# A change to a kernel

A Trainium2 kernel in Tile for eight cores. Each change is traced through the code before it is run; then its result is given, and at the end why.

## The inputs

From the reference program:

~~~python
kernel_name = 'mk_hybrid_d1_jaxref_r8_85569f'
~~~

The reference program's inputs, by name, type and shape, before any split over the cores:

~~~text
L0_attn_a_hidden_states: bfloat16 [2, 1024, 512]
L0_attn_a_Wq: bfloat16 [512, 512]
L0_attn_a_Wc: bfloat16 [512, 64]
L0_attn_a_Wk: bfloat16 [64, 512]
L0_attn_a_Wv: bfloat16 [64, 512]
L0_attn_a_Wo: bfloat16 [512, 512]
L0_attn_b_w_attn: bfloat16 [512, 1536]
L0_attn_b_b_attn: bfloat16 [1536]
L0_attn_b_w_proj: bfloat16 [512, 512]
L0_attn_b_b_proj: bfloat16 [512]
L0_ffn_lora_A: bfloat16 [8, 16, 512]
L0_ffn_lora_B: bfloat16 [8, 512, 16]
L0_ffn_W: bfloat16 [512, 512]
L0_ffn_bias: bfloat16 [512]
L0_ffn_lora_weights: bfloat16 [8]
~~~

## The kernel

This version passes the check below. Lines that stand in the diff are not repeated here, as marked.

~~~python
import math
import ml_dtypes
import numpy as np
import concourse.bass as bass
import concourse.tile as tile
from concourse import mybir
from concourse.libnrt import PhysicalAddress, get_dma_mask_from_physical, logical_to_physical_core_id
BF = mybir.dt.bfloat16
F32 = mybir.dt.float32
HF = mybir.dt.float16
ALU = mybir.AluOpType
ACTF = mybir.ActivationFunctionType
POOL = mybir.EngineType.Pool
NODE = 128
# ... lines 15 to 20 stand in the diff
    return logical_to_physical_core_id(lg, par, trn_type="TRN2")
def _engines(ps, dsts, per):
    taken, out = 0, []
    for pd in dsts:
        free = get_dma_mask_from_physical(ps, pd) & ~taken
        mine = [e for e in range(16) if free >> e & 1][:per]
        assert len(mine) == per, (ps, pd, hex(free))
        m = sum(1 << e for e in mine)
        taken |= m
        out.append(m)
    return out
def _bf(a):
    return np.asarray(a, np.float32).astype(ml_dtypes.bfloat16)
def _tables():
    pos = np.arange(1024, dtype=np.float32)
    inv = (1.0 / np.float32(10000.0) ** (np.arange(0, 16, 2, dtype=np.float32) / np.float32(16))).astype(np.float32)
    fr = inv[:, None] * pos[None, :]
    cos16 = np.cos(np.concatenate([fr, fr], 0)).astype(np.float32)
    sin16 = np.sin(np.concatenate([fr, fr], 0)).astype(np.float32)
    sin16[:8] *= -1.0
    cos = np.tile(cos16, (8, 1))
    sin = np.tile(sin16, (8, 1))
    base = np.float32(2 ** (-2 ** (-(math.log2(32) - 3))))
    slopes = (base ** np.arange(1, 33, dtype=np.float32)).astype(np.float32)
    s16 = slopes * np.float32(16)
# ... lines 46 to 74 stand in the diff
        self.i = {k.replace("L0_", ""): v for k, v in ins.items()}
    def sb(self, shape, dt, name):
        return self.pool.tile(shape, dt, name=name)
    def ms(self, shape, dt):
# ... lines 79 to 117 stand in the diff
        self.wo = sb([128, 4, 512], BF, "wo")
        self.wp = sb([128, 4, 512], BF, "wp")
        self.w = sb([128, 4, 512], BF, "w")
        self.la = sb([128, 512], BF, "la")
        self.lb = sb([128, 4, 8, 16], BF, "lb")
# ... lines 123 to 134 stand in the diff
            S.dma_start(out=self.lb[:, o], in_=I["ffn_lora_B"][:, 128 * o:128 * o + 128, :].rearrange("n p r -> p n r"))
# ... lines 136 to 154 stand in the diff
        ident = self.ident if dt == BF else self.ident_h[:]
        for k in range(4):
            nc.tensor.transpose(ps[:, k, :], xn[:, 128 * k:128 * k + 128], ident)
        if eng == "act":
            nc.scalar.copy(out=dst, in_=ps[:])
        else:
            nc.vector.tensor_copy(out=dst, in_=ps[:])
    def ln_pre(self, h):
        nc = self.nc
        st = self.wk_pool.tile([128, 4, 6], F32, name="st", tag="st")
        mv = self.wk_pool.tile([128, 4, 2], F32, name="mv", tag="mv")
        rs = self.wk_pool.tile([128, 4], F32, name="rs", tag="rs")
        for half in range(2):
            for j in (2 * half, 2 * half + 1):
# ... lines 169 to 212 stand in the diff
            self.nc.vector.tensor_scalar(out=self.kza[:, i, 512 * h:512 * h + 512], in0=self.kc_a[h][:], scalar1=self.hm[:, i:i + 1],
                                         scalar2=None, op0=ALU.mult)
    def v_a(self, h):
        nc = self.nc
        ps = self.ms([128, 4, 128], F32)
# ... lines 218 to 235 stand in the diff
        self.weff = self.sb([128, 4, 512], BF, "weff")
        lw32 = self.sb([128, 1], F32, "lw32")
        nc.vector.tensor_scalar(out=lw32[:], in0=self.lw[:], scalar1=2.0, scalar2=None, op0=ALU.mult)
        ps = self.ms([128, 512], BF)
# ... lines 240 to 282 stand in the diff
        sc = u["sc"] = self.sc()
        n = 128 * (u["t0"] + u["nt"] - u["qs"])
        u["n"], u["W"] = n, 128 * u["nt"]
        flat = sc[:].rearrange("p a b -> p (a b)")
        for i, h in enumerate(u["hs"]):
# ... lines 288 to 322 stand in the diff
        if u["last"]:
            self.norm(u)
    def norm(self, u):
        nc = self.nc
# ... lines 327 to 333 stand in the diff
        nc.vector.tensor_tensor(out=dst, in0=pv[:, :, 0:16].rearrange("p (j h) d -> p j h d", h=nh),
                                in1=rc.rearrange("p (j h o) -> p j h o", h=nh, o=1).broadcast_to([128, nt, nh, 16]), op=ALU.mult)
    def att_out(self, ph, c):
        nc = self.nc
        t0, nt = CHUNKS[c]
        ps = self.ms([128, 4, 128], BF)
        for j in range(nt):
            nc.tensor.transpose(ps[:, j, :], self.at[ph][:, t0 + j].rearrange("p h d -> p (h d)"), self.ident)
        nc.vector.tensor_copy(out=self.atT[ph][:, t0:t0 + nt, :], in_=ps[:, 0:nt, :])
        self.send_tiles(ph, c)
    def arms(self):
        for arm in self.tc.SwitchCoreId([POOL], n=4 * NODE):
            r = arm.logical % 8
            base = (arm.logical - r) % NODE
            par = arm.node_id_4 & 1
            yield arm, r, [_phys(base + j, par) for j in range(8)]
    def tr(self, src, dst, pd, m, sem):
        pa = PhysicalAddress.from_phys(pd)
        return bass.RemoteDMATransfer(dma_engine_mask=m, src=src, dst=bass.Dst(dst, rid=pa.rid, pnc=pa.pnc, write_sem=sem.sem))
    def send_tiles(self, ph, c):
        t0, nt = CHUNKS[c]
        sem, recv = self.sem[ph][c], self.a2[ph][c]
        for arm, r, ps in self.arms():
            own = [ps[r // 4 * 4 + (t0 + j) % 4] for j in range(nt)]
            ms = _engines(arm.pa.phys, own, 16 // nt)
            self.cc.remote_dma_fused([self.tr(self.atT[ph][:, t0 + j, :], recv[:, r % 4, :], own[j], ms[j], sem) for j in range(nt)])
            if r % 4 in [(t0 + j) % 4 for j in range(nt)]:
                self.cc.wait_inc(sem, 4 * (16 // nt), acquire=[recv[:]])
    def send_ln(self, c):
        t0, nt = CHUNKS[c]
        sem = self.sem["g"][c]
        for arm, r, ps in self.arms():
            if r % 4 in [(t0 + j) % 4 for j in range(nt)]:
                dst = [ps[r // 4 * 4 + j] for j in range(4)]
                ms = _engines(arm.pa.phys, dst, 4)
                t = 4 * (t0 // 4) + r % 4
                self.cc.remote_dma_fused([self.tr(self.l2o[c][:], self.l2[c][:, t - t0], dst[j], ms[j], sem) for j in range(4)])
        self.cc.wait_inc(sem, 4 * nt, acquire=[self.l2[c][:]])
    def send_out(self, c):
        t0, nt = CHUNKS[c]
        sem = self.sem["o"][c]
        recv = self.fin[c]
        for arm, r, ps in self.arms():
            if r % 4 in [(t0 + j) % 4 for j in range(nt)]:
                m = _engines(arm.pa.phys, [ps[0]], 8)
                j = r % 4 - t0 % 4
                self.cc.remote_dma_fused([self.tr(self.x4[c][:], recv[:, r // 4, j], ps[0], m[0], sem)])
            if r == 0:
                self.cc.wait_inc(sem, 2 * nt * 8, acquire=[recv[:]])
    def store(self, c):
        t0, nt = CHUNKS[c]
        for b in range(2):
            self.nc.sync.dma_start(out=self.out[b, 128 * t0:128 * (t0 + nt), :].rearrange("(t p) d -> p t d", p=128),
                                   in_=self.fin[c][:, b])
    def ln_tile(self, x, name):
        nc = self.nc
        st = self.wk_pool.tile([128, 6], F32, name="st1", tag="st1")
        mv = self.wk_pool.tile([128, 2], F32, name="mv1", tag="mv1")
        rs = self.wk_pool.tile([128, 1], F32, name="rs1", tag="rs1")
        nc.vector.bn_stats(out=st[:], in_=x[:])
        nc.vector.bn_aggr(out=mv[:], in_=st[:])
        nc.vector.tensor_scalar(out=mv[:, 1:2], in0=mv[:, 1:2], scalar1=EPS, scalar2=None, op0=ALU.add)
        nc.gpsimd.tensor_tensor(out=rs[:], in0=mv[:, 1:2], in1=self.mhalf[:], op=ALU.pow)
# ... lines 397 to 431 stand in the diff
        n = 128 * nt
# ... lines 433 to 477 stand in the diff
            tc.sbuf_pool(name="sb", bufs=1) as self.pool,
            tc.sbuf_pool(name="wkp", bufs=2) as self.wk_pool,
            tc.tile_pool(name="ps", bufs=1, space=bass.MemoryType.PSUM) as self.psum,
        ):
# ... lines 482 to 488 stand in the diff
            self.qa = sb([128, 1024], HF, "qa")
            self.kza = sb([128, 8, 1024], HF, "kza")
            self.va = sb([128, 8, 8, 17], BF, "va")
            self.vb = sb([128, 8, 8, 17], BF, "vb")
            self.qb = sb([128, 2, 1024], BF, "qb")
            self.kzb = sb([128, 8, 1024], BF, "kzb")
            self.kc_a = {}
            self.at = {p: sb([128, 8, 8, 16], BF, "at" + p) for p in "ab"}
            self.atT = {p: sb([128, 8, 128], BF, "atT" + p) for p in "ab"}
            self.a2 = {p: [sb([128, 4, 128], BF, f"a2{p}{c}") for c in range(3)] for p in "ab"}
            self.l2o = [sb([128, 4, 128], BF, f"l2o{c}") for c in range(3)]
            self.l2 = [sb([128, nt, 4, 128], BF, f"l2_{c}") for c, (_, nt) in enumerate(CHUNKS)]
            self.x2 = [sb([128, 512], F32, f"x2_{c}") for c in range(3)]
            self.x4 = [sb([128, 512], BF, f"x4_{c}") for c in range(3)]
# ... lines 503 to 518 stand in the diff
                self.sem = {"a": s[0:3], "b": s[3:6], "g": s[6:9], "o": s[9:12]}
# ... lines 520 to 597 stand in the diff
    Kern(tc, ins, outs).run()
~~~

## The check

Each version is built for the chip and then run in the instruction-level simulator with its race detector on. The run must end, and the outputs must be finite and agree with the reference within bounds. A version can fail by a data race, a semaphore race, a deadlock, NaN or inf, wrong values, a read of memory that it has not written, or a refusal by the build. The simulator fills memory that was never written with NaN and refuses most reads of bytes that still belong to an earlier tile. Tile gives a tile its slot at its first write; tiles of one tag take their slots in the order in which the code first writes them, while other ready work may be reordered; a deadlock over slots is found when the kernel is built.

## Change 1, to the kernel above

~~~diff
--- before.py
+++ after.py
@@ -15,6 +15,7 @@
 EPS = 1e-5
 CHUNKS = [(0, 4), (4, 2), (6, 2)]
 SHIFT_A = 60.0
+RATE = 1.1
 def input_shard_spec():
     return {}
 def _phys(lg, par):
@@ -46,29 +47,21 @@
     s1 = _bf(s16).astype(np.float32)
     s2 = _bf(s16 - s1).astype(np.float32)
     ph, pl = np.floor(pos / 32) * 32, pos % 32
-    augq = np.zeros((4, 128, 2, 1024), np.float32)
-    augk = np.zeros((4, 128, 2, 1024), np.float32)
+    qrow = np.stack([np.ones_like(pos)] * 3 + [ph, pl, ph, pl, np.zeros_like(pos)])
+    krow = np.zeros((4, 8, 8, 1024), np.float32)
     for g in range(4):
-        for grp in range(2):
-            for i in range(4):
-                h = 8 * g + 4 * grp + i
-                r = 32 * i + 16
-                for j, s in enumerate((s1[h], s2[h])):
-                    augq[g, r + 2 * j:r + 2 * j + 2, grp] = s
-                    augk[g, r + 2 * j, grp], augk[g, r + 2 * j + 1, grp] = ph, pl
-                    augq[g, r + 4 + 2 * j, grp], augq[g, r + 5 + 2 * j, grp] = ph, pl
-                    augk[g, r + 4 + 2 * j:r + 6 + 2 * j, grp] = -s
-    ident = np.eye(128, dtype=np.float32)
-    neg = np.where(np.arange(128)[:, None] > np.arange(128)[None, :], -1e30, 0.0)
-    row0 = np.zeros((128, 512), np.float32)
-    row0[0] = 1.0
-    cb = np.concatenate([ident, neg, row0], 1)
-    hm = np.zeros((128, 12), np.float32)
+        for i in range(8):
+            h = 8 * g + i
+            t = (s1[h].astype(np.float64) + s2[h].astype(np.float64)) * pos
+            for j in range(3):
+                krow[g, j, i] = _bf(t).astype(np.float32)
+                t = t - krow[g, j, i]
+            krow[g, 3:5, i] = -s1[h]
+            krow[g, 5:7, i] = -s2[h]
+    hm = np.zeros((128, 8), np.float32)
     for h in range(8):
         hm[16 * h:16 * h + 16, h] = 1.0
-    for i in range(4):
-        hm[32 * i:32 * i + 32, 8 + i] = 1.0
-    return cos, sin, _bf(augq), _bf(augk), _bf(cb), hm
+    return cos.astype(np.float16), sin.astype(np.float16), _bf(qrow), _bf(krow), _bf(np.eye(128)), hm
 class Kern:
     def __init__(self, tc, ins, outs):
         self.tc, self.nc, self.ins, self.out = tc, tc.nc, ins, outs[0]
@@ -79,39 +72,43 @@
         return self.psum.tile(shape, dt, name="ms", tag="ms", bufs=2)
     def load(self):
         nc, I = self.nc, self.i
-        cos, sin, augq, augk, cb, hm = _tables()
+        cos, sin, qrow, krow, ident, hm = _tables()
         t = {n: nc.inline_tensor(a, name="tb_" + n) for n, a in
-             dict(cos=cos, sin=sin, augq=augq, augk=augk, cb=cb, hm=hm).items()}
+             dict(cos=cos, sin=sin, qrow=qrow, krow=krow, ident=ident, hm=hm).items()}
         sb = self.sb
-        pid = nc.sync.partition_id()
-        g, b = pid % 4, pid // 4
-        xr = I["attn_a_hidden_states"][:, :, :].rearrange("b (t p) d -> p (b t) d", p=128)
+        S, A = nc.sync, nc.scalar
         self.xt = sb([128, 8, 512], BF, "xt")
-        self.cb = sb([128, 768], BF, "cb")
-        self.hm = sb([128, 12], F32, "hm")
+        self.id_t = sb([128, 128], BF, "ident")
+        self.hm = sb([128, 8], F32, "hm")
         self.wq = sb([128, 4, 128], BF, "wq")
         self.wqr = sb([128, 4, 8, 2, 8], BF, "wqr")
         self.wc = sb([128, 4, 128], BF, "wc")
         self.wk = sb([128, 128], BF, "wk")
         self.wkr = sb([128, 8, 2, 8], BF, "wkr")
         self.wv = sb([128, 128], BF, "wv")
-        self.cos = sb([128, 1024], F32, "cos")
-        self.sin = sb([128, 1024], F32, "sin")
-        nc.vector.memset(self.wc[:], 0.0)
-        nc.vector.memset(self.wk[:], 0.0)
-        nc.vector.memset(self.wv[:], 0.0)
-        S, A = nc.sync, nc.scalar
-        A.dma_start(out=self.cb[:], in_=t["cb"][:, :])
+        self.cos = sb([128, 1024], HF, "cos")
+        self.sin = sb([128, 1024], HF, "sin")
+        self.ident = self.id_t[:]
+        for w in (self.wc, self.wk, self.wv):
+            nc.vector.memset(w[:], 0.0)
+        for grp in range(2):
+            lo = 64 * (1 - grp)
+            nc.gpsimd.memset(self.qb[lo:lo + 64, grp, :], 0.0)
+            nc.gpsimd.memset(self.kzb[lo:lo + 64, 4 * grp:4 * grp + 4, :].rearrange("p a c -> p (a c)"), 0.0)
+        A.dma_start(out=self.id_t[:], in_=t["ident"][:, :])
         A.dma_start(out=self.wc[:, :, 0:64], in_=I["attn_a_Wc"][:, :].rearrange("(k p) c -> p k c", p=128))
-        A.dma_start(out=self.hm[:], in_=t["hm"][:, :])
         A.dma_start(out=self.cos[:], in_=t["cos"][:, :])
         A.dma_start(out=self.sin[:], in_=t["sin"][:, :])
+        A.dma_start(out=self.hm[:], in_=t["hm"][:, :])
+        pid = S.partition_id()
+        g, b = pid % 4, pid // 4
+        xr = I["attn_a_hidden_states"][:, :, :].rearrange("b (t p) d -> p (b t) d", p=128)
+        cols = bass.ds(g * 128, 128)
         for i in range(2):
             S.dma_start(out=self.xt[:, 2 * i:2 * i + 2, :], in_=xr[:, bass.ds(b * 8 + 2 * i, 2), :])
-        cols = bass.ds(g * 128, 128)
         S.dma_start(out=self.wk[0:64, :], in_=I["attn_a_Wk"][:, cols])
+        S.dma_start(out=self.wq[:], in_=I["attn_a_Wq"][:, cols].rearrange("(k p) c -> p k c", p=128))
         S.dma_start(out=self.wv[0:64, :], in_=I["attn_a_Wv"][:, cols])
-        S.dma_start(out=self.wq[:], in_=I["attn_a_Wq"][:, cols].rearrange("(k p) c -> p k c", p=128))
         for i in range(2, 4):
             S.dma_start(out=self.xt[:, 2 * i:2 * i + 2, :], in_=xr[:, bass.ds(b * 8 + 2 * i, 2), :])
         self.xo = sb([128, 2, 512], BF, "xo")
@@ -123,12 +120,8 @@
         self.lw = sb([128, 1], BF, "lw")
         self.br = sb([128, 2, 512], BF, "br")
         self.wat = sb([128, 4, 3, 128], BF, "wat")
-        self.bat = sb([1, 3, 128], BF, "bat")
-        self.augq = sb([128, 2, 1024], BF, "augq")
-        self.augk = sb([128, 2, 1024], BF, "augk")
-        nc.gpsimd.memset(self.br[:], 0.0)
-        for s in range(2):
-            S.dma_start(out=self.xo[:, s:s + 1, :], in_=xr[:, bass.ds(b * 8 + 4 * s + g, 1), :])
+        self.bqk = sb([128, 2], BF, "bqk")
+        self.bv = sb([128, 128], BF, "bv")
         S.dma_start(out=self.w[:], in_=I["ffn_W"][:, :].rearrange("(o p) d -> p o d", p=128))
         S.dma_start(out=self.la[:], in_=I["ffn_lora_A"][:, :, :].rearrange("n r d -> (n r) d"))
         for o in range(4):
@@ -136,19 +129,33 @@
         for n in range(8):
             S.dma_start(out=self.lw[16 * n:16 * n + 16, :],
                         in_=I["ffn_lora_weights"][n:n + 1].rearrange("(a b) -> a b", b=1).broadcast_to([16, 1]))
-        S.dma_start(out=self.br[0:1, 0, :], in_=I["ffn_bias"][:].rearrange("(a d) -> a d", a=1))
-        S.dma_start(out=self.br[0:1, 1, :], in_=I["attn_b_b_proj"][:].rearrange("(a d) -> a d", a=1))
+        for s in range(2):
+            S.dma_start(out=self.xo[:, s:s + 1, :], in_=xr[:, bass.ds(b * 8 + 4 * s + g, 1), :])
         S.dma_start(out=self.wo[:], in_=I["attn_a_Wo"][:, :].rearrange("(k p) c -> p k c", p=128))
+        S.dma_start(out=self.br[:, 0, :], in_=I["ffn_bias"][:].rearrange("(a d) -> a d", a=1).broadcast_to([128, 512]))
+        S.dma_start(out=self.br[:, 1, :], in_=I["attn_b_b_proj"][:].rearrange("(a d) -> a d", a=1).broadcast_to([128, 512]))
         war = I["attn_b_w_attn"][:, :].rearrange("(k p) (s c) -> p k s c", p=128, s=3)
-        for s in range(3):
+        for s in (1, 0, 2):
             S.dma_start(out=self.wat[:, :, s, :], in_=war[:, :, s, cols])
-        S.dma_start(out=self.bat[:], in_=I["attn_b_b_attn"][:].rearrange("(a s c) -> a s c", a=1, s=3)[:, :, cols])
-        S.dma_start(out=self.augq[:], in_=t["augq"][bass.ds(g, 1), :, :, :].rearrange("o p a c -> (o p) a c"))
-        S.dma_start(out=self.augk[:], in_=t["augk"][bass.ds(g, 1), :, :, :].rearrange("o p a c -> (o p) a c"))
+        ba = I["attn_b_b_attn"][:].rearrange("(s c o) -> s c o", s=3, o=1)
+        for s in range(2):
+            S.dma_start(out=self.bqk[:, s:s + 1], in_=ba[s, cols, :])
+        S.dma_start(out=self.bv[:], in_=I["attn_b_b_attn"][:].rearrange("(s a c) -> s a c", s=3, a=1)[2, :, cols].broadcast_to([128, 128]))
+        for grp in range(2):
+            lo = 64 * (1 - grp)
+            S.dma_start(out=self.qb[lo:lo + 8, grp, :], in_=t["qrow"][:, :])
+            S.dma_start(out=self.kzb[lo:lo + 8, 4 * grp:4 * grp + 4, :],
+                        in_=t["krow"][bass.ds(g, 1), :, 4 * grp:4 * grp + 4, :].rearrange("o p a c -> (o p) a c"))
         S.dma_start(out=self.wp[:], in_=I["attn_b_w_proj"][:, :].rearrange("(k p) c -> p k c", p=128))
-        self.ident = self.cb[:, 0:128]
-        self.neg = self.cb[:, 128:256]
-        self.row0 = self.cb[:, 256:768]
+    def clear(self):
+        G = self.nc.gpsimd
+        G.memset(self.va[:].rearrange("p a b c -> p (a b) c")[:, :, 16:17], 1.0)
+        G.memset(self.vb[:].rearrange("p a b c -> p (a b) c")[:, :, 16:17], 1.0)
+        for c in (1, 2):
+            G.memset(self.a2["a"][c][:], 0.0)
+            G.memset(self.a2["b"][c][:], 0.0)
+        for f in self.fin:
+            G.memset(f[:].rearrange("p a b c -> p (a b c)"), 0.0)
     def transpose_out(self, xn, dst, eng, dt=BF):
         nc = self.nc
         ps = self.ms([128, 4, 128], dt)
@@ -169,44 +176,64 @@
                 nc.vector.bn_stats(out=st[:, j, :], in_=self.xt[:, 4 * h + j, :])
                 nc.vector.bn_aggr(out=mv[:, j, :], in_=st[:, j, :])
             sl = slice(2 * half, 2 * half + 2)
-            nc.scalar.activation(out=rs[:, sl], in_=mv[:, sl, 1], func=ACTF.Ln, bias=self.eps[:])
-            nc.scalar.activation(out=rs[:, sl], in_=rs[:, sl], func=ACTF.Exp, scale=-0.5)
+            if h == 0:
+                nc.scalar.activation(out=rs[:, sl], in_=mv[:, sl, 1], func=ACTF.Ln, bias=self.eps[:])
+                nc.scalar.activation(out=rs[:, sl], in_=rs[:, sl], func=ACTF.Exp, scale=-0.5)
+            else:
+                nc.vector.tensor_scalar(out=rs[:, sl], in0=mv[:, sl, 1], scalar1=EPS, scalar2=None, op0=ALU.add)
+                nc.gpsimd.tensor_tensor(out=rs[:, sl], in0=rs[:, sl], in1=self.mhalf[:].broadcast_to([128, 2]), op=ALU.pow)
+        yield 2
         for j in range(4):
             xn = self.wk_pool.tile([128, 512], HF, name="xn", tag="xn")
             nc.vector.tensor_scalar(out=xn[:], in0=self.xt[:, 4 * h + j, :], scalar1=mv[:, j, 0:1], scalar2=rs[:, j:j + 1],
                                     op0=ALU.subtract, op1=ALU.mult)
             t = 4 * h + j
-            self.transpose_out(xn, self.lnT[:, :, 128 * t:128 * t + 128], "act", HF)
+            self.transpose_out(xn, self.lnT[:, :, 128 * t:128 * t + 128], "act" if h == 0 else "dve", HF)
+            yield 1
+    def evac(self, out, in_, h):
+        if h == 0:
+            self.nc.scalar.copy(out=out, in_=in_)
+        else:
+            self.nc.vector.tensor_copy(out=out, in_=in_)
     def lat(self, h):
         nc = self.nc
         ps = self.ms([128, 512], F32)
         for k in range(4):
             nc.tensor.matmul(ps[:], lhsT=self.wc[:, k, :], rhs=self.lnT[:, k, 512 * h:512 * h + 512], start=k == 0, stop=k == 3)
-        nc.scalar.copy(out=self.latT[:, 512 * h:512 * h + 512], in_=ps[:])
-    def rope(self, ps, dst, h):
+            if k < 3:
+                yield 0
+        self.evac(self.latT[:, 512 * h:512 * h + 512], ps[:], h)
+        yield 2
+    def rope(self, get, dst, h):
         nc = self.nc
         sl = slice(512 * h, 512 * h + 512)
-        t1 = self.wk_pool.tile([128, 512], F32, name="t1", tag="t1")
-        t2 = self.wk_pool.tile([128, 512], F32, name="t2", tag="t2")
-        nc.vector.tensor_tensor(out=t1[:], in0=ps[:, 0, :], in1=self.cos[:, sl], op=ALU.mult)
-        nc.vector.tensor_tensor(out=t2[:], in0=ps[:, 1, :], in1=self.sin[:, sl], op=ALU.mult)
-        nc.vector.tensor_tensor(out=dst, in0=t1[:], in1=t2[:], op=ALU.add)
+        t = []
+        for v, tab in enumerate((self.cos, self.sin)):
+            ps = self.ms([128, 512], F32)
+            for _ in get(v, ps):
+                yield 0
+            x = self.wk_pool.tile([128, 512], F32, name=f"t{v}", tag=f"t{v}")
+            nc.vector.tensor_tensor(out=x[:], in0=ps[:], in1=tab[:, sl], op=ALU.mult)
+            t.append(x)
+            yield 1
+        nc.vector.tensor_tensor(out=dst, in0=t[0][:], in1=t[1][:], op=ALU.add)
     def q_a(self, h):
         nc = self.nc
-        ps = self.sc()
-        for v, w in enumerate((self.wq, self.wqr)):
+        def get(v, ps):
             for k in range(4):
-                nc.tensor.matmul(ps[:, v, :], lhsT=(w[:, k, :] if v == 0 else w[:, k].rearrange("p a b c -> p (a b c)")),
-                                 rhs=self.lnT[:, k, 512 * h:512 * h + 512], start=k == 0, stop=k == 3)
-        self.rope(ps, self.qa[:, 512 * h:512 * h + 512], h)
+                w = self.wq[:, k, :] if v == 0 else self.wqr[:, k].rearrange("p a b c -> p (a b c)")
+                nc.tensor.matmul(ps[:], lhsT=w, rhs=self.lnT[:, k, 512 * h:512 * h + 512], start=k == 0, stop=k == 3)
+                if k < 3:
+                    yield
+        yield from self.rope(get, self.qa[:, 512 * h:512 * h + 512], h)
     def k_a(self, h):
         nc = self.nc
-        ps = self.sc()
-        nc.tensor.matmul(ps[:, 0, :], lhsT=self.wk[:], rhs=self.latT[:, 512 * h:512 * h + 512], start=True, stop=True)
-        nc.tensor.matmul(ps[:, 1, :], lhsT=self.wkr[:].rearrange("p a b c -> p (a b c)"),
-                         rhs=self.latT[:, 512 * h:512 * h + 512], start=True, stop=True)
+        def get(v, ps):
+            w = self.wk[:] if v == 0 else self.wkr[:].rearrange("p a b c -> p (a b c)")
+            nc.tensor.matmul(ps[:], lhsT=w, rhs=self.latT[:, 512 * h:512 * h + 512], start=True, stop=True)
+            return ()
         kc = self.wk_pool.tile([128, 512], HF, name="kc", tag="kc", bufs=2)
-        self.rope(ps, kc[:], h)
+        yield from self.rope(get, kc[:], h)
         self.kc_a[h] = kc
     def kz_a(self, h, hs):
         for i in hs:
@@ -218,18 +245,18 @@
         for j in range(4):
             t = 4 * h + j
             nc.tensor.matmul(ps[:, j, :], lhsT=self.latT[:, 128 * t:128 * t + 128], rhs=self.wv[:], start=True, stop=True)
-        nc.vector.tensor_copy(out=self.va[:, 4 * h:4 * h + 4, :, 0:16], in_=ps[:].rearrange("p t (h d) -> p t h d", h=8))
+        self.evac(self.va[:, 4 * h:4 * h + 4, :, 0:16], ps[:].rearrange("p t (h d) -> p t h d", h=8), h)
+        yield 1
     def prep_early(self):
         nc = self.nc
         self.ident_h = self.sb([128, 128], HF, "identh")
-        nc.vector.tensor_copy(out=self.ident_h[:], in_=self.ident)
+        nc.scalar.copy(out=self.ident_h[:], in_=self.ident)
         for half in range(2):
-            nc.vector.tensor_copy(out=self.wkr[:, :, half, :],
+            nc.gpsimd.tensor_copy(out=self.wkr[:, :, half, :],
                                   in_=self.wk[:].rearrange("p (h s d) -> p h s d", h=8, s=2)[:, :, 1 - half, :])
         for half in range(2):
-            for k in range(4):
-                nc.vector.tensor_copy(out=self.wqr[:, k, :, half, :],
-                                      in_=self.wq[:, k, :].rearrange("p (h s d) -> p h s d", h=8, s=2)[:, :, 1 - half, :])
+            nc.gpsimd.tensor_copy(out=self.wqr[:, :, :, half, :],
+                                  in_=self.wq[:].rearrange("p k (h s d) -> p k h s d", h=8, s=2)[:, :, :, 1 - half, :])
     def prep_lora(self):
         nc = self.nc
         self.lbT = self.sb([128, 512], BF, "lbT")
@@ -240,43 +267,36 @@
         for o in range(4):
             nc.tensor.transpose(ps[:, 128 * o:128 * o + 128], self.lb[:, o].rearrange("p n r -> p (n r)"), self.ident)
         nc.vector.tensor_scalar(out=self.lbT[:], in0=ps[:], scalar1=lw32[:], scalar2=None, op0=ALU.mult)
-    def prep_weff(self, d):
-        nc = self.nc
-        ps = self.ms([128, 512], F32)
-        nc.tensor.matmul(ps[:], lhsT=self.la[:, 128 * d:128 * d + 128], rhs=self.lbT[:], start=True, stop=False, skip_group_check=True)
-        for o in range(4):
-            nc.tensor.matmul(ps[:, 128 * o:128 * o + 128], lhsT=self.w[:, o, 128 * d:128 * d + 128], rhs=self.ident,
-                             start=False, stop=o == 3, skip_group_check=True)
-        nc.vector.tensor_copy(out=self.weff[:, d, :], in_=ps[:])
-    def prep_b(self):
-        nc = self.nc
-        self.wqk = self.sb([128, 4, 2, 2, 4, 32], BF, "wqk")
-        self.bqk = self.sb([128, 2, 2, 4, 32], BF, "bqk")
-        self.bv = self.sb([128, 128], BF, "bv")
-        nc.gpsimd.memset(self.wqk[:].rearrange("p a b c d e -> p (a b c d e)"), 0.0)
-        nc.gpsimd.memset(self.bqk[:].rearrange("p b c d e -> p (b c d e)"), 0.0)
-        nc.gpsimd.memset(self.bv[:], 0.0)
-    def prep_b2(self):
-        nc = self.nc
-        for s in range(2):
-            for k in range(4):
-                nc.gpsimd.tensor_copy(out=self.wqk[:, k, s, :, :, 0:16].rearrange("p g h d -> p (g h) d"),
-                                      in_=self.wat[:, k, s, :].rearrange("p (h d) -> p h d", h=8))
-            nc.gpsimd.tensor_copy(out=self.bqk[0:1, s, :, :, 0:16].rearrange("p g h d -> p (g h) d"),
-                                  in_=self.bat[:, s, :].rearrange("p (h d) -> p h d", h=8))
-        nc.gpsimd.tensor_copy(out=self.bv[0:1, :], in_=self.bat[:, 2, :])
+        self.bqk32 = self.sb([128, 2], F32, "bqk32")
+        nc.vector.tensor_copy(out=self.bqk32[:], in_=self.bqk[:])
+        yield 1
+        for d in range(4):
+            ps = self.ms([128, 512], F32)
+            nc.tensor.matmul(ps[:], lhsT=self.la[:, 128 * d:128 * d + 128], rhs=self.lbT[:], start=True, stop=False, skip_group_check=True)
+            yield 0
+            for o in range(4):
+                nc.tensor.matmul(ps[:, 128 * o:128 * o + 128], lhsT=self.w[:, o, 128 * d:128 * d + 128], rhs=self.ident,
+                                 start=False, stop=o == 3, skip_group_check=True)
+            nc.vector.tensor_copy(out=self.weff[:, d, :], in_=ps[:])
+            yield 1
     def sc(self):
         return self.psum.tile([128, 2, 512], F32, name="sc", tag="sc", bufs=2)
     def units(self, ph):
         us = []
         for c, (t0, nt) in enumerate(CHUNKS):
             nh = 8 // nt
-            for hg in range(8 // nh):
-                kts = range(8 if ph == "a" else t0 + nt)
-                for kt in kts:
-                    qs = t0 if ph == "a" else max(t0, kt)
-                    us.append(dict(ph=ph, c=c, t0=t0, nt=nt, nh=nh, hg=hg, hs=range(hg * nh, hg * nh + nh), kt=kt, qs=qs,
-                                   first=kt == 0, last=kt == kts[-1]))
+            nhg = 8 // nh
+            last = 7 if ph == "a" else t0 + nt - 1
+            order = [(hg, kt) for hg in range(nhg) for kt in range(last + 1)]
+            if ph == "a" and c == 0:
+                order = [(hg, kt) for half in range(2) for hg in range(nhg) for kt in range(4 * half, 4 * half + 4)]
+            for hg, kt in order:
+                qs = t0 if ph == "a" else max(t0, kt)
+                pair = ph == "a" and c == 0
+                us.append(dict(ph=ph, c=c, t0=t0, nt=nt, nh=nh, hg=hg, hs=range(hg * nh, hg * nh + nh), kt=kt, qs=qs,
+                               bank=(ph, c, hg // 2 if pair else hg), off=136 * (hg % 2) if pair else 0,
+                               first=kt == 0 and not (pair and hg % 2), last=kt == last,
+                               end=kt == last and hg == nhg - 1, begin=kt == 0 and hg == 0))
         return us
     def S(self, u):
         nc = self.nc
@@ -288,35 +308,34 @@
             o = flat[:, i * u["W"]:i * u["W"] + n]
             kt = slice(128 * u["kt"], 128 * u["kt"] + 128)
             q = slice(128 * u["qs"], 128 * u["qs"] + n)
-            if u["ph"] == "a":
-                nc.tensor.matmul(o, lhsT=self.kza[:, h, kt], rhs=self.qa[:, q], start=True, stop=True, skip_group_check=True)
-            else:
-                diag = u["kt"] >= u["t0"]
-                nc.tensor.matmul(o, lhsT=self.kzb[:, h, kt], rhs=self.qb[:, h // 4, q], start=True, stop=not diag, skip_group_check=True)
-                if diag:
-                    nc.tensor.matmul(o[:, 0:128], lhsT=self.ident, rhs=self.neg, start=False, stop=True, skip_group_check=True)
+            kz, qq = (self.kza, self.qa[:, q]) if u["ph"] == "a" else (self.kzb, self.qb[:, h // 4, q])
+            nc.tensor.matmul(o, lhsT=kz[:, h, kt], rhs=qq, start=True, stop=True, skip_group_check=True)
     def E(self, u):
         nc = self.nc
         n, W, nh = u["n"], u["W"], u["nh"]
-        p = u["p"] = self.wk_pool.tile([128, 1024], BF, name="pt", tag="pt", bufs=3)
+        p = u["p"] = self.wk_pool.tile([128, 1024], BF, name="pt", tag="pt", bufs=4)
         src = u["sc"][:].rearrange("p a b -> p (a b)").rearrange("p (h w) -> p h w", w=W)[:, :, 0:n]
         dst = p[:].rearrange("p (h w) -> p h w", w=W)[:, :, 0:n]
         if u["ph"] == "a":
-            nc.scalar.activation(out=dst, in_=src, func=ACTF.Exp, scale=0.25, bias=self.nshift[:])
+            nc.scalar.activation(out=dst, in_=src, func=ACTF.Exp, scale=0.25, bias=-SHIFT_A)
         else:
             nc.scalar.activation(out=dst, in_=src, func=ACTF.Exp, scale=1.0 / 16.0)
+            if u["kt"] >= u["t0"]:
+                d = dst[:, :, 0:128]
+                nc.gpsimd.affine_select(out=d, in_=d, pattern=[[0, nh], [1, 128]], compare_op=ALU.is_ge, fill=self.zero,
+                                        base=0, channel_multiplier=-1)
     def PV(self, u):
         nc = self.nc
-        key = (u["ph"], u["c"], u["hg"])
-        if u["first"]:
-            self.pv = self.psum.tile([128, 512], F32, name="pv", tag="pv", bufs=2)
+        first = u["first"]
+        if first:
+            self.pvs[u["bank"]] = self.psum.tile([128, 512], F32, name="pv", tag="pv", bufs=2)
+        pv = self.pvs[u["bank"]]
         v = self.va if u["ph"] == "a" else self.vb
         d = u["qs"] - u["t0"]
-        first = u["first"]
         for i, h in enumerate(u["hs"]):
             for j in range(d, u["nt"]):
-                idx = j * u["nh"] + i
-                nc.tensor.matmul(self.pv[:, 17 * idx:17 * idx + 17],
+                idx = u["off"] + 17 * (j * u["nh"] + i)
+                nc.tensor.matmul(pv[:, idx:idx + 17],
                                  lhsT=u["p"][:, i * u["W"] + 128 * (j - d):i * u["W"] + 128 * (j - d) + 128],
                                  rhs=v[:, u["kt"], h, :], start=first, stop=u["last"], skip_group_check=True)
                 first = False
@@ -327,7 +346,7 @@
         nt, nh = u["nt"], u["nh"]
         c0 = (64 if u["ph"] == "b" else 0) + 8 * u["t0"] + u["hg"] * 8
         rc = self.rc[:, c0:c0 + 8]
-        pv = self.pv[:, 0:136].rearrange("p (x e) -> p x e", e=17)
+        pv = self.pvs[u["bank"]][:, u["off"]:u["off"] + 136].rearrange("p (x e) -> p x e", e=17)
         nc.vector.reciprocal(out=rc, in_=pv[:, :, 16])
         at = self.at[u["ph"]]
         dst = at[:, u["t0"]:u["t0"] + nt, u["hg"] * nh:u["hg"] * nh + nh, :]
@@ -397,35 +416,43 @@
         xn = self.wk_pool.tile([128, 512], BF, name="xn1", tag="xn1")
         nc.vector.tensor_scalar(out=xn[:], in0=x[:], scalar1=mv[:, 0:1], scalar2=rs[:], op0=ALU.subtract, op1=ALU.mult)
         return xn
-    def lin(self, lhs, w, bias):
+    def lin(self, lhs, w):
         nc = self.nc
         ps = self.ms([128, 512], F32)
-        if bias is not None:
-            nc.tensor.matmul(ps[:], lhsT=self.row0[:, 0:128], rhs=bias, start=True, stop=False)
         for k in range(4):
-            nc.tensor.matmul(ps[:], lhsT=lhs(k), rhs=w[:, k, :], start=(k == 0 and bias is None), stop=k == 3)
+            nc.tensor.matmul(ps[:], lhsT=lhs(k), rhs=w[:, k, :], start=k == 0, stop=k == 3)
+            if k < 3:
+                yield 0
         return ps
+    def padd(self, x, which, name):
+        y = self.wk_pool.tile([128, 512], F32, name=name, tag=name, bufs=2)
+        self.nc.gpsimd.tensor_tensor(out=y[:], in0=x[:], in1=self.br[:, which, :], op=ALU.add)
+        return y
+    def ffn(self, xn, res, dst):
+        nc = self.nc
+        lT = self.wk_pool.tile([128, 4, 128], BF, name="lT", tag="lT")
+        self.transpose_out(xn, lT[:], "dve")
+        yield 1
+        ps = yield from self.lin(lambda k: lT[:, k, :], self.weff)
+        nc.vector.tensor_tensor(out=dst[:], in0=ps[:], in1=res[:], op=ALU.add)
     def mid(self, c):
         nc = self.nc
         slot = 0 if c == 0 else 1
-        ps = self.lin(lambda k: self.a2["a"][c][:, k, :], self.wo, None)
+        ps = yield from self.lin(lambda k: self.a2["a"][c][:, k, :], self.wo)
         x1 = self.wk_pool.tile([128, 512], F32, name="x1", tag="x1", bufs=2)
         nc.vector.tensor_tensor(out=x1[:], in0=ps[:], in1=self.xo[:, slot, :], op=ALU.add)
-        yield
         xn = self.ln_tile(x1, "m1")
-        yield
-        lT = self.wk_pool.tile([128, 4, 128], BF, name="lT", tag="lT")
-        self.transpose_out(xn, lT[:], "dve")
-        yield
-        ps = self.lin(lambda k: lT[:, k, :], self.weff, self.br[:, 0, :])
-        x2 = self.x2[c]
-        nc.vector.tensor_tensor(out=x2[:], in0=ps[:], in1=x1[:], op=ALU.add)
-        yield
+        x1b = self.padd(x1, 0, "x1b")
+        yield 3
+        x2 = self.wk_pool.tile([128, 512], F32, name="x2", tag="x2", bufs=2)
+        yield from self.ffn(xn, x1b, x2)
         xn = self.ln_tile(x2, "m2")
-        yield
+        self.nc.gpsimd.tensor_tensor(out=self.x2[c][:], in0=x2[:], in1=self.br[:, 1, :], op=ALU.add)
+        yield 3
         self.transpose_out(xn, self.l2o[c][:], "dve")
         self.send_ln(c)
-        yield
+        yield 4
+        yield from self.qkv(c)
     def qkv(self, c):
         nc = self.nc
         t0, nt = CHUNKS[c]
@@ -433,45 +460,44 @@
         sl = slice(128 * t0, 128 * t0 + n)
         l2 = self.l2[c]
         for s in (1, 0):
-            for grp in range(2):
-                ps = self.ms([128, 512], F32)
-                nc.tensor.matmul(ps[:, 0:n], lhsT=self.bqk[:, s, grp].rearrange("p h d -> p (h d)"), rhs=self.row0[:, 0:n],
-                                 start=True, stop=False)
-                for k in range(4):
-                    nc.tensor.matmul(ps[:, 0:n], lhsT=self.wqk[:, k, s, grp].rearrange("p h d -> p (h d)"), rhs=l2[:, :, k, :],
-                                     start=False, stop=k == 3)
-                if s == 0:
-                    nc.vector.tensor_tensor(out=self.qb[:, grp, sl], in0=ps[:, 0:n], in1=self.augq[:, grp, sl], op=ALU.add)
-                else:
-                    kc = self.wk_pool.tile([128, 512], BF, name="kcb", tag="kcb", bufs=2)
-                    nc.vector.tensor_tensor(out=kc[:, 0:n], in0=ps[:, 0:n], in1=self.augk[:, grp, sl], op=ALU.add)
-                    for i in range(4):
-                        nc.vector.tensor_scalar(out=self.kzb[:, 4 * grp + i, sl], in0=kc[:, 0:n], scalar1=self.hm[:, 8 + i:9 + i],
-                                                scalar2=None, op0=ALU.mult)
-                yield
+            ps = self.ms([128, 512], F32)
+            for k in range(4):
+                nc.tensor.matmul(ps[:, 0:n], lhsT=self.wat[:, k, s, :], rhs=l2[:, :, k, :], start=k == 0, stop=k == 3)
+                if k < 3 and (nt == 4 or k == 1):
+                    yield 0
+            if s == 0:
+                for grp in range(2):
+                    r = slice(64 * grp, 64 * grp + 64)
+                    nc.vector.tensor_scalar(out=self.qb[r, grp, sl], in0=ps[r, 0:n], scalar1=self.bqk32[r, 0:1], scalar2=None, op0=ALU.add)
+            else:
+                kc = self.wk_pool.tile([128, 512], BF, name="kcb", tag="kcb", bufs=2)
+                nc.vector.tensor_scalar(out=kc[:, 0:n], in0=ps[:, 0:n], scalar1=self.bqk32[:, 1:2], scalar2=None, op0=ALU.add)
+                for i in range(8):
+                    r = slice(64 * (i // 4), 64 * (i // 4) + 64)
+                    nc.vector.tensor_scalar(out=self.kzb[r, i, sl], in0=kc[r, 0:n], scalar1=self.hm[r, i:i + 1],
+                                            scalar2=None, op0=ALU.mult)
+            yield 1
         ps = self.ms([128, 4, 128], F32)
         for j in range(nt):
-            nc.tensor.matmul(ps[:, j, :], lhsT=self.row0[:, 0:128], rhs=self.bv[:], start=True, stop=False)
             for k in range(4):
-                nc.tensor.matmul(ps[:, j, :], lhsT=l2[:, j, k, :], rhs=self.wat[:, k, 2, :], start=False, stop=k == 3)
-        nc.vector.tensor_copy(out=self.vb[:, t0:t0 + nt, :, 0:16], in_=ps[:, 0:nt].rearrange("p t (h d) -> p t h d", h=8))
-        yield
+                nc.tensor.matmul(ps[:, j, :], lhsT=l2[:, j, k, :], rhs=self.wat[:, k, 2, :], start=k == 0, stop=k == 3)
+            if j < nt - 1:
+                yield 0
+        nc.vector.tensor_tensor(out=self.vb[:, t0:t0 + nt, :, 0:16], in0=ps[:, 0:nt].rearrange("p t (h d) -> p t h d", h=8),
+                                in1=self.bv[:].rearrange("p (o h d) -> p o h d", o=1, h=8).broadcast_to([128, nt, 8, 16]), op=ALU.add)
+        yield 1
     def tail(self, c):
         nc = self.nc
-        ps = self.lin(lambda k: self.a2["b"][c][:, k, :], self.wp, self.br[:, 1, :])
+        ps = yield from self.lin(lambda k: self.a2["b"][c][:, k, :], self.wp)
         x3 = self.wk_pool.tile([128, 512], F32, name="x3", tag="x3", bufs=2)
         nc.vector.tensor_tensor(out=x3[:], in0=ps[:], in1=self.x2[c][:], op=ALU.add)
-        yield
         xn = self.ln_tile(x3, "m3")
-        yield
-        lT = self.wk_pool.tile([128, 4, 128], BF, name="lT", tag="lT")
-        self.transpose_out(xn, lT[:], "dve")
-        yield
-        ps = self.lin(lambda k: lT[:, k, :], self.weff, self.br[:, 0, :])
-        nc.vector.tensor_tensor(out=self.x4[c][:], in0=ps[:], in1=x3[:], op=ALU.add)
+        x3b = self.padd(x3, 0, "x3b")
+        yield 3
+        yield from self.ffn(xn, x3b, self.x4[c])
         self.send_out(c)
         self.store(c)
-        yield
+        yield 1
     def run(self):
         tc, nc = self.tc, self.nc
         with (
@@ -482,7 +508,7 @@
             sb = self.sb
             self.eps = sb([128, 1], F32, "eps")
             self.mhalf = sb([128, 1], F32, "mhalf")
-            self.nshift = sb([128, 1], F32, "nshift")
+            self.pvs = {}
             self.rc = sb([128, 128], F32, "rc")
             self.lnT = sb([128, 4, 1024], HF, "lnT")
             self.latT = sb([128, 1024], HF, "latT")
@@ -503,16 +529,11 @@
             self.fin = [sb([128, 2, nt, 512], BF, f"fin{c}") for c, (_, nt) in enumerate(CHUNKS)]
             nc.vector.memset(self.eps[:], EPS)
             nc.vector.memset(self.mhalf[:], -0.5)
-            nc.vector.memset(self.nshift[:], -SHIFT_A)
+            nc.scalar.preload_act_table_set("natural_log_exp_and_others")
             self.load()
-            nc.gpsimd.memset(self.va[:].rearrange("p a b c -> p (a b) c")[:, :, 16:17], 1.0)
-            nc.gpsimd.memset(self.vb[:].rearrange("p a b c -> p (a b) c")[:, :, 16:17], 1.0)
-            for c in (1, 2):
-                nc.gpsimd.memset(self.a2["a"][c][:], 0.0)
-                nc.gpsimd.memset(self.a2["b"][c][:], 0.0)
-            for f in self.fin:
-                nc.gpsimd.memset(f[:].rearrange("p a b c -> p (a b c)"), 0.0)
-            self.prep_b()
+            self.prep_early()
+            self.clear()
+            self.zero = nc.gpsimd.to_reg(0.0)
             shared = [t[:] for p in "ab" for t in self.a2[p]] + [t[:] for t in self.l2] + [t[:] for t in self.fin]
             with tc.collective(replica_groups=[list(range(8))], shared_outs=shared, sems=12) as self.cc:
                 s = self.cc.sems
@@ -520,78 +541,79 @@
                 with tc.manual_schedule(engines={mybir.EngineType.PE, mybir.EngineType.Activation, mybir.EngineType.DVE}):
                     self.body()
     def body(self):
-        self.prep_early()
-        self.ln_pre(0)
-        self.lat(0)
-        self.k_a(0)
-        self.q_a(0)
+        for gen in (self.ln_pre(0), self.lat(0), self.k_a(0), self.q_a(0)):
+            for _ in gen:
+                pass
         self.kz_a(0, range(2))
-        self.v_a(0)
-        self.ln_pre(1)
-        self.lat(1)
-        self.k_a(1)
-        self.kz_a(1, range(2))
-        self.v_a(1)
-        def rest():
-            for i in range(2, 8):
-                self.kz_a(0, [i])
-                self.kz_a(1, [i])
-                yield
-            self.q_a(1)
-            yield
-            self.prep_lora()
-            yield
-            for d in range(4):
-                self.prep_weff(d)
-                yield
-            self.prep_b2()
-            yield
-        ua, ub = self.units("a"), self.units("b")
-        us = ua + ub
-        fill = {0: [(rest(), 1)]}
-        na = [0]
+        for _ in self.v_a(0):
+            pass
+        def half1():
+            self.kz_a(0, (2, 3))
+            yield from self.ln_pre(1)
+            self.kz_a(0, range(4, 8))
+            yield from self.lat(1)
+            yield from self.k_a(1)
+            self.kz_a(1, range(2))
+            yield from self.v_a(1)
+            for i in range(2, 8, 2):
+                self.kz_a(1, [i, i + 1])
+                yield 1
+            yield from self.q_a(1)
+            yield from self.prep_lora()
+        us = self.units("a") + self.units("b")
+        N = len(us)
+        end = {(u["ph"], u["c"]): k for k, u in enumerate(us) if u["end"]}
+        starts = {0: [half1()]}
+        mids = [self.mid(c) for c in range(3)]
         for c in range(3):
-            na.append(na[-1] + sum(1 for u in ua if u["c"] == c))
-        nb = [len(ua)]
-        for c in range(3):
-            nb.append(nb[-1] + sum(1 for u in ub if u["c"] == c))
-        for c in range(3):
-            fill.setdefault(na[c + 1] + 3, []).append((self.mid(c), 2 if c < 2 else 1))
-        qstart = {0: na[2] + 7, 1: na[3] + 7, 2: nb[1] + 5}
-        for c in range(3):
-            fill.setdefault(qstart[c], []).append((self.qkv(c), 1))
+            starts.setdefault(end["a", c] + 4, []).append(mids[c])
         for c in range(2):
-            fill.setdefault(nb[c + 1] + 4, []).append((self.tail(c), 2))
+            starts.setdefault(end["b", c] + 5, []).append(self.tail(c))
         active = []
-        N = len(us)
+        hold = None
+        credit = 0.0
+        def step(item, k):
+            nonlocal hold
+            r = next(item[0], None)
+            hold = item if r == 0 else None
+            if r is None:
+                active.remove(item)
+            elif r > 1:
+                item[1] = k + r
+            return r is not None
+        def finish(item, k):
+            while item in active and step(item, k):
+                pass
         self.S(us[0])
         self.S(us[1])
         for k, u in enumerate(us):
             self.E(u)
             if k + 2 < N:
                 nxt = us[k + 2]
-                if nxt["ph"] == "b" and nxt["first"] and nxt["hg"] == 0:
-                    for gen, _ in [a for a in active if a[0].__name__ == "qkv"]:
-                        for _ in gen:
-                            pass
-                    for key in sorted(x for x in fill if x > k):
-                        for it in list(fill[key]):
-                            if it[0].__name__ == "qkv" and qstart[nxt["c"]] == key:
-                                fill[key].remove(it)
-                                for _ in it[0]:
-                                    pass
+                if nxt["ph"] == "b" and nxt["begin"]:
+                    if hold is not None and hold[0] is not mids[nxt["c"]]:
+                        it = hold
+                        while hold is not None:
+                            step(it, k)
+                    for it in [a for a in active if a[0] is mids[nxt["c"]]]:
+                        finish(it, k)
                 self.S(nxt)
-            self.PV(u)
-            if u["last"] and u["hg"] == 8 // u["nh"] - 1:
-                self.att_out(u["ph"], u["c"])
-            active += [[g_, e] for g_, e in fill.pop(k, [])]
-            for a in list(active):
-                if k % a[1] == 0:
-                    if next(a[0], "done") == "done":
-                        active.remove(a)
-        for a in active:
-            for _ in a[0]:
-                pass
+            if k >= 1:
+                self.PV(us[k - 1])
+                if us[k - 1]["end"]:
+                    self.att_out(us[k - 1]["ph"], us[k - 1]["c"])
+            active += [[g_, k] for g_ in starts.pop(k, [])]
+            credit = min(credit + RATE * u["n"] * u["nh"] / 1024, 2.0)
+            while credit >= 1.0:
+                item = hold or next((a for a in active if a[1] <= k), None)
+                if item is None:
+                    break
+                step(item, k)
+                credit -= 1.0
+        self.PV(us[-1])
+        self.att_out("b", 2)
+        for it in list(active):
+            finish(it, N)
         for _ in self.tail(2):
             pass
 def kernel(tc, ins, outs):
~~~

### Trace

1. Hunks in diff order.
- `RATE = 1.1` feeds the new scheduler loop.
- `_tables` drops augq, augk, neg and row0. It adds `qrow` [8,1024] and `krow` [4,8,8,1024], makes cos and sin fp16, and cuts `hm` to 8 columns.
- `load` zeroes the spare halves of `qb` and `kzb`, loads the rows and broadcasts the biases; `clear()` holds the memsets.
- `ln_pre`, `lat`, `rope`, `q_a`, `k_a`, `v_a` become generators, and q and k use tag `ms` instead of `sc`.
- `prep_weff` folds into `prep_lora`; `prep_b` and `prep_b2` go.
- `units` interleaves phase a chunk 0 and pairs two head groups per `pv` bank.
- `S` loses the mask matmul, `E` gains `affine_select`, `PV` uses `self.pvs`.
- `lin`, `padd`, `ffn`, `mid`, `qkv` and `tail` add biases off PE.
- `run` and `body` have a credit scheduler and PV one unit late.

2. Are `qb` and `kzb` fully written before use? For grp 0, lo is 64: rows 64..127 are zeroed, then rows 64..71 come from DMA. `qkv` writes `r = slice(64 * grp, 64 * grp + 64)`, rows 0..63. For grp 1 the halves swap. Heads 0..3 own rows 0..63 through `hm[r, i:i+1]`, so head 5 takes rows 80..95 inside 64..127. Both tiles are made before `self.load()`. All 128 rows are covered.

3. Is the position term the same? The row products are 1·(t0+t1+t2) from krow rows 0..2, then -s1(ph+pl) and -s2(ph+pl), and row 7 is zero. The sum is s16·(k−q). The value ph reaches 992 = 31·32 and pl reaches 31, both exact in bf16. Three bf16 pieces carry t to about fp32 accuracy. It matches the removed aug tables.

4. The causal mask. The old -1e30 was added before Exp; now Exp runs unmasked on the diagonal tile. Largest slope: base = 2^-0.25 = 0.841 for head 0. At k−q = 127 the argument is about 106.8 plus qk/16, above fp32's exp limit near 88.7. Head 1 gives 0.707·127 = 89.8. So core group 0 writes inf into `pt` above the diagonal. Does it survive? `affine_select(... pattern=[[0, nh], [1, 128]], compare_op=ALU.is_ge, base=0, channel_multiplier=-1)` keeps column − partition ≥ 0, i.e. q ≥ k, and fills the rest with 0. The condition `u["kt"] >= u["t0"]` and `qs = max(t0, kt)` make columns 0:128 the diagonal tile. All overflow positions are replaced before PV by a select, not a product. The inf is transient; the printed check demands finite outputs. Whether an intermediate inf is itself refused stays an exposure.

5. Do the filler steps write `kza` in time? Each chunk 0 unit adds 1.1·512·2/1024 = 1.1 credit.
- k=0: `kz_a(0,(2,3))` and the statistics, resume at 2. S(us[4]), heads 2 and 3, is at k=2. Fine.
- k=2 makes two steps (capped at 2.0), k=3 and k=4 one each: the four xn tiles. k=5: `kz_a(0, range(4, 8))` and the first lat matmul. S(us[8]) comes at k=6, so it fits by one.
- k=8 ends lat, resume at 10. k=10 makes two rope steps. k=11: kc, `kz_a(1, range(2))`, `v_a(1)`. S(us[16]) is at k=14 and its PV at k=17.
- k=12..14 give heads 2..7 of half 1; S(us[20]) is at k=18.
- `q_a(1)` runs from k=15 to about 23; S(us[32]) is at k=30. `prep_lora` ends near 32, before mid 0 starts at 35.

6. Phase b readiness. Ends are 31, 47, 63, then 79, 91, 107. Begins for b are units 64, 80, 92, met at k=62, 78, 90. Mids start at 35, 51, 67, so each is in `active` or finished, and `finish(it, k)` completes qkv before `self.S(nxt)`. Does `att_out` precede each reader? Phase a: emitted at k=32, 48, 64. Tails start at 84 and 96 after emissions at 80 and 92. `tail(2)` follows the last `att_out`.

7. Accumulation in the paired bank. hg 0 kt 0 has start=True on its first matmul only; hg 1 has `first` false and off 136, columns 136..271 of 512. The Trainium skill's PSUM page says such a start clears the whole bank's bits over the written quadrants, and a later matmul without it overwrites where clear. hg 1 therefore begins clean and hg 0's sums are not cleared. Bank 1 starts at hg 2. Two `pv` slots hold both; unit 32 takes the slot freed by the norms after unit 23. Norm reads and PE writes of one bank are ordered as accesses to one tile.

8. Slots of `ms`: can a held group deadlock with `att_out`? The held tile takes one of two, `att_out` the other, and its copy does not depend on the held group. Other generators cannot step while `hold` is set, except in the final `finish`, where one slot is still free. PSUM banks: sc 4 + ms 2 + pv 2 = 8. `pt` with 4 buffers covers the one-unit lag. At most two mids or tails overlap, and x1, x1b, x2, lT and xn1 each have 2 buffers.

9. Biases. x2 = lin + (x1 + ffn_bias); `self.x2[c]` = x2 + proj bias and feeds x3; x4 uses x3 + ffn_bias; LN reads the plain sums. q and k take `bqk32` columns 0 and 1, and v takes `bv` on columns 0:16 only. Each bias enters once.

10. Operand legality. GpSimd's new operations (`padd`, pow, select, weight copies) touch SBUF only. Vector operations take one PSUM tensor. Row slices start at 0 or 64 with scalar and input in the same quadrant. `bias=-SHIFT_A` is an immediate, which the skill's ScalarE page allows; how the builder lowers it is not printed. `nshift` has no printed reader left. The matmul `l2[:, :, k, :]` is nt·128 ≤ 512 columns.

11. Pool order. Sends precede waits inside each block, and every core has one program, so a wait needs only sends that earlier steps feed. Counts `4 * (16 // nt)`, `4 * nt` and `2 * nt * 8` are unchanged. The `a2` memsets for c 1 and 2 and those of `fin` remain in `clear()`, before the collective.

12. Weighing: the riskiest new access is PV's read of `pt` on diagonal tiles holding inf; the `affine_select` with fill zero closes it for the outputs. If intermediates are checked for finiteness, E would come first; the immediate bias is a lesser exposure as a refusal. No race, starvation or wrong index was found. The forecast is a pass.

Verdict before the run: it passes the check (chance of passing: 64 in 100).

### Result

The version produced NaN or inf.

~~~text
concourse.bass_interp.WorkerFailure: Worker process crashed during simulation: 5 (exit code 1)
Worker 5 raised bass_rust.NonfiniteError: dt.float32@sc_3773_set:[[1024, 128], [1, 1024]]_acted has 231 nonfinite elements, 0.176239013671875%
~~~

## Trying a fix

Step 4 found this fault and step 12 weighed it as the lesser risk. The `[1, 1024]` view of `sc_3773` fits `n` = 512, likely phase b's first diagonal tile, and `_acted` marks Exp's result. The 231 nonfinite elements sit near the 256 from step 4's slopes alone.

~~~diff
--- before.py
+++ after.py
@@ -17,4 +17,5 @@
 SHIFT_A = 60.0
 RATE = 1.1
+SHIFT_B = 40.0
 def input_shard_spec():
     return {}
@@ -320,5 +321,5 @@
             nc.scalar.activation(out=dst, in_=src, func=ACTF.Exp, scale=0.25, bias=-SHIFT_A)
         else:
-            nc.scalar.activation(out=dst, in_=src, func=ACTF.Exp, scale=1.0 / 16.0)
+            nc.scalar.activation(out=dst, in_=src, func=ACTF.Exp, scale=1.0 / 16.0, bias=-SHIFT_B)
             if u["kt"] >= u["t0"]:
                 d = dst[:, :, 0:128]
~~~

The largest argument falls from about 107 to 67, so Exp stays finite before `affine_select`. The same factor stands in numerator and denominator and cancels in `norm`; a diagonal term near exp(-40) is still a normal number in fp32 and bf16. No tile or count changes. The risks are that the reported worker 5 failed in phase a instead, or that a later fault was hidden. Chance of passing: 77 in 100.

The patched version passed the check.

The run confirms that the lower argument is accepted; it shows neither which unit overflowed nor which core worker 5 is, and the patched version was not run on a chip. The patch cures the overflow for these inputs and gives up no overlap. It leaves less room for small terms. The try's "weighed as the lesser risk" is false: step 12 gives "a lesser exposure" to the immediate bias and puts `E` first if intermediates are checked.

## Why change 1 failed

The deciding rule is that an intermediate inf in the result of an activation fails. It comes from the message, which counts nonfinite elements in the result of an activation and not in an output. Before the change the matmul that added `self.neg` (-1e30) protected these lines: Exp never saw a raw score above the diagonal.

The patch brings the argument back under fp32's limit before the select. A scaled score, position bias included, above about 128.7 would still overflow.

On a chip the inf would be replaced by the select before `PV` reads it (not run), so only the checker objects.

The trace in hindsight. Step 4 had the overflow and its arithmetic. It then read the check as one of finite outputs only: "The inf is transient; the printed check demands finite outputs". The list of failures in the same check says "NaN or inf" without limiting it to outputs. Taking that entry at its word would have turned the overflow into the forecast. Step 12 then kept an overflow that was certain by step 4's numbers as a conditional exposure behind a pass. The select closes only what `PV` reads, not what `nc.scalar.activation` produces.

Step 4 also counted no elements. Without the qk term, head 0 overflows at k−q = 106..127, which is 22+21+…+1 = 253 elements, and head 1 adds 3, so the overflow is not marginal.

Step 11 treats `wait_inc` as a position in Pool's order. By default it executes nothing, and later accesses to the `acquire=` buffers wait. Its conclusion does not suffer. The immediate bias that step 10 left open stands in the patched version too, so it is no fault.

To carry over. When a causal mask moves from before Exp to after it, bound the unmasked argument at the far corner of the diagonal tile, position bias included. Under a checker that inspects intermediates, treat an overflow there as the failure even if a later select discards it.
